# A change to a kernel

A Trainium2 kernel in raw Bass. Each change is traced through the code before it is run; then its result is given, and at the end why.

## The inputs

From the reference program:

~~~python
kernel_name = 'mk_rec_standalone_d1_rec_r8_d3ff70'
_drawn_inputs = setup_inputs
def setup_inputs(seed: int=0):
    np.random.seed(seed)
    _w = jnp.asarray
    def _rec_inputs():
        import jax
        import jax.numpy as jnp
        _rk = jax.random.key(seed)
        r_sae_features = jax.random.uniform(jax.random.fold_in(_rk, 1), (1024, 2048), jnp.float32, 0.0, 1)
        return r_sae_features
    r_sae_features = _rec_inputs()
    def _L0_rec_setup():
        import jax, jax.numpy as jnp
        import numpy as np
        B, N, D, O = (1024, 2048, 512, 512)
        key = jax.random.key(seed)
        ks = jax.random.split(key, 8)
        s = lambda k, shape, scale: jax.random.normal(k, shape, dtype=jnp.float32) * scale
        return {'sae_features': jax.random.uniform(ks[0], (B, N), dtype=jnp.float32), 'emb': s(ks[1], (N, D), 0.02), 'linear_w': s(ks[2], (O, N), 0.01), 'linear_b': s(ks[3], (O,), 0.01), 'mlp1_w': s(ks[4], (D, D), 0.04), 'mlp1_b': s(ks[5], (D,), 0.01), 'mlp2_w': s(ks[6], (O, D), 0.04), 'mlp2_b': s(ks[7], (O,), 0.01)}
    _L0_rec_all = _L0_rec_setup()
    _L0_rec_in = {k: v for k, v in _L0_rec_all.items() if k in ('emb', 'linear_w', 'linear_b', 'mlp1_w', 'mlp1_b', 'mlp2_w', 'mlp2_b')}
    del _L0_rec_all
    return {'r_sae_features': r_sae_features, 'L0_rec_emb': _L0_rec_in['emb'], 'L0_rec_linear_w': _L0_rec_in['linear_w'], 'L0_rec_linear_b': _L0_rec_in['linear_b'], 'L0_rec_mlp1_w': _L0_rec_in['mlp1_w'], 'L0_rec_mlp1_b': _L0_rec_in['mlp1_b'], 'L0_rec_mlp2_w': _L0_rec_in['mlp2_w'], 'L0_rec_mlp2_b': _L0_rec_in['mlp2_b']}
def setup_inputs(seed=0):
    import zlib
    import numpy as np
    out = dict(_drawn_inputs(seed))
    spreads = {}
    factors = {}
    for name, (base, spread) in spreads.items():
        noise = np.random.default_rng([zlib.crc32(name.encode()), seed]).standard_normal(out[name].shape)
        drawn = base * np.exp(spread * noise) if base else spread * noise
        out[name] = jnp.asarray(drawn.astype(out[name].dtype))
    for name, factor in factors.items():
        out[name] = (out[name] * factor).astype(out[name].dtype)
    return out
~~~

## The kernel

This version passes the check below. Parts that the changes do not touch are left out, as marked.

~~~python
from contextlib import ExitStack
import concourse.bass as bass
from concourse import mybir
F32 = mybir.dt.float32
F32R = mybir.dt.float32r
ALU = mybir.AluOpType
ACT = mybir.ActivationFunctionType
P = 128
PB, PA, PC, PE_, PD, PF, PG = range(7)
STEPS = 4
SL_STEPS = 7 * STEPS
A12, A21, A11, A22 = range(4)
# ... lines 13 to 15 left out
BANK_SET = {PA: 0, PB: 1, PC: 1, PE_: 0, PD: 1, PF: 0, PG: 0}
FRESH = (PA, PB, PC)
C_AT = {PB: 0, PA: 0, PD: 2, PE_: 2, PC: 6, PF: 6, PG: 4}
RING = 3
QA, QB, QE, QC, QF, QD, QG = range(7)
Q_STEPS = 7 * STEPS
Q_RING = 4
Q_FRESH = (QA, QB, QC)
MA, MC, ME, MB, MF, MD, MG = range(7)
M_BANK = {MA: 0, MC: 2, ME: 0, MB: 6, MF: 0, MD: 2, MG: 0}
# ... lines 26 to 32 stand in the diff
def build(nc, xT, emb, linT, w1T, w2T, bias, outT):
    KT, _, B = xT.shape
    D = emb.shape[2]
    DT = D // P
    NB = 512
    H = B // NB
# ... lines 39 to 45 stand in the diff
        def sem(name):
            return ctx.enter_context(nc.semaphore(name))
        RING_AT, X_AT, SIG_AT, WRAW_AT, TAU_AT, S_AT, LIN_AT = 0, 48, 112, 128, 152, 168, 184
        R12_AT, R21_AT, R11_AT = X_AT, X_AT + 16, X_AT + 32
        base = (nc.sbuf_base + 31) // 32 * 32
        ctx.enter_context(nc.sbuf_tensor("arena", [P, 200 * 256], F32))
        b_sb = ctx.enter_context(nc.sbuf_tensor("b_sb", [P, 3, DT], F32))
# ... lines 53 to 76 left out
        w2_raw = at("w2_raw", [P, DT, D], R11_AT + 8)
        w1_hi = at("w1_hi", [P, DT, D], SIG_AT, F32R)
        w1_lo = at("w1_lo", [P, DT, D], SIG_AT + 8, F32R)
        w2_hi = at("w2_hi", [P, DT, D], R21_AT + 8, F32R)
        w2_lo = at("w2_lo", [P, DT, D], RING_AT + 32, F32R)
        q_part = at("q_part", [P, 4, NB], R11_AT + 8)
        n_sum = [at("n_sum0", [P, 4, NB], R21_AT), at("n_sum1", [P, 4, NB], RING_AT + 24)]
# ... lines 84 to 86 left out
        m_at = {MA: WRAW_AT, MC: R12_AT, ME: R12_AT + 8, MB: TAU_AT, MF: RING_AT, MD: RING_AT + 8, MG: RING_AT + 16}
# ... lines 88 to 93 left out
        v_hi = at("v_hi", [P, 8, NH], RING_AT + 40, F32R)
        v_lo = at("v_lo", [P, 8, NH], WRAW_AT + 8, F32R)
        l_at = {LA: WRAW_AT, LG: TAU_AT, LC: RING_AT, LE: RING_AT + 8, LB: R12_AT + 8, LF: R12_AT, LD: RING_AT + 16}
        l_hi = [at(f"l_hi{i}", [P, 2, NB], l_at[i], F32R) for i in range(7)]
        l_lo = [at(f"l_lo{i}", [P, 2, NB], l_at[i] + 4, F32R) for i in range(7)]
        y_part = [at(f"y_part{k}", [P, 2, NB], SIG_AT + 4 * k) for k in range(3)]
        psum = ctx.enter_context(nc.psum_tensor("psum", [P, BANKS, NB], F32))
# ... lines 101 to 134 left out
        qx_lo_ready = sem("qx_lo_ready")
        qw_hi_ready = sem("qw_hi_ready")
        qw_lo_ready = sem("qw_lo_ready")
        q_step_done = sem("q_step_done")
# ... lines 139 to 143 left out
        qf_summed = sem("qf_summed")
# ... lines 145 to 158 left out
        u_ready = sem("u_ready")
        n_ready = sem("n_ready")
        t_ready = sem("t_ready")
        t_hi_ready = sem("t_hi_ready")
        t_lo_ready = sem("t_lo_ready")
        m_hi_ready = sem("m_hi_ready")
        m_lo_ready = sem("m_lo_ready")
        m_bank_summed = sem("m_bank_summed")
        m_done = sem("m_done")
        z_begun = sem("z_begun")
        z_done = sem("z_done")
# ... lines 170 to 175 stand in the diff
        v_lo_ready = sem("v_lo_ready")
        n2_ready = sem("n2_ready")
        l_hi_ready = sem("l_hi_ready")
        l_lo_ready = sem("l_lo_ready")
        l_bank_summed = sem("l_bank_summed")
        l_part_summed = sem("l_part_summed")
        l_done = sem("l_done")
        y_copied = sem("y_copied")
        y_added = [sem(f"y_added{k}") for k in range(3)]
        y_begun = sem("y_begun")
        y_ready = sem("y_ready")
        w1_hi_ready = sem("w1_hi_ready")
        w1_lo_ready = sem("w1_lo_ready")
        w2_hi_ready = sem("w2_hi_ready")
        w2_lo_ready = sem("w2_lo_ready")
# ... lines 191 to 214 left out
        def q_source(m):
            i, j = divmod(m, STEPS)
            return sig_part(j) if i == QC else x_part({QA: A11, QB: A12, QE: A11, QF: A21, QD: A12, QG: A22}[i], j)
        def f_source(p):
            i, h = divmod(p, 2)
            return {QA: f11, QB: f21, QE: f11, QC: t1, QF: f12, QD: f22, QG: f21}[i][:, 4 * h:4 * h + 4, :]
        def m_source(i):
            if i in (MA, MB, MG):
                j = {MA: 6, MB: 4, MG: 0}[i]
                return s[:, j:j + 2, :]
            k = 2 * {MC: 0, ME: 1, MF: 2, MD: 3}[i]
            return n_sum[k // 4][:, k % 4:k % 4 + 2, :]
# ... lines 227 to 234 left out
        def _(sp):
# ... lines 236 to 240 left out
            def load_w(n):
                if n >= RING and (n - RING) // STEPS in (PC, PE_):
                    sp.wait_ge(w_combined, w_combinings(n - RING))
                elif n >= RING + 2:
                    sp.wait_ge(w_lo_ready, n - RING)
                elif n == RING + 1:
                    sp.wait_ge(w1_halves_lo, 2)
                elif n == RING:
# ... lines 249 to 272 left out
            for t in range(2):
                sp.dma_start(x[:, A12 * 8 + 2 + t, :], xT[10 + t, :, 0:NB]).then_inc(x1_loaded[t], 16)
                for src, c0 in ((emb, 0), (linT, NH)):
                    sp.dma_start(w_raw[0][:, 2 + t, c0:c0 + NH], src[10 + t, :, 0:NH]).then_inc(w1_landed[t], 16)
            for n in range(2, SL_STEPS):
# ... lines 278 to 283 left out
                if n == 3:
                    sp.dma_start(b_sb[:], bias).then_inc(b_loaded, 16)
# ... lines 286 to 304 left out
            sp.wait_ge(qx_lo_ready, (QE + 1) * STEPS)
# ... lines 306 to 308 left out
            sp.wait_ge(qf_summed, 16)
            sp.dma_start(w2_raw[:], w2T.rearrange("t p n -> p t n")).then_inc(w2_loaded, 16)
            for n, (j, c0, c1) in enumerate(RESULTS):
                h, o = divmod(j, DT)
                sp.wait_ge(y_ready, n + 1)
                sp.dma_start(outT[o, :, h * NB + c0:h * NB + c1], lin[:, j, c0:c1]).then_inc(stored, 16)
            sp.wait_ge(stored, 16 * len(RESULTS))
        @block.gpsimd
        def _(gp):
            def sum_z1(j):
                gp.wait_ge(z1_begun, j + 1)
                gp.wait_ge(r_squared[A22], j + 1)
                gp.dma_start(sig_part(j), x_part(A22, j), accum_op=ALU.add).then_inc(z1_summed[j], 16)
            def sum_z3(j):
                gp.wait_ge(r_squared[A21], j + 1)
                gp.wait_ge(r_squared[A11], j + 1)
                gp.dma_start(x_part(A21, j), x_part(A11, j), accum_op=ALU.add).then_inc(z3_summed[j], 16)
            def sum_z2(j):
                gp.wait_ge(z1_summed[j], 16)
                gp.wait_ge(z3_summed[j], 16)
                gp.wait_ge(qx_lo_ready, j + 1)
                gp.dma_start(x_part(A11, j), sig_part(j), accum_op=ALU.add).then_inc(z2_summed[j], 16)
            def sum_z4(j):
                gp.wait_ge(z2_summed[j], 16)
                gp.wait_ge(qx_lo_ready, STEPS + j + 1)
                gp.dma_start(x_part(A12, j), x_part(A11, j), accum_op=ALU.add).then_inc(z4_summed[j], 16)
            def sum_t4(h):
                gp.wait_ge(t2_ready, h + 1)
                gp.wait_ge(qw_lo_ready, 2 * QB + h + 1)
                gp.dma_start(f_half(f21, h), f_half(f11, h), accum_op=ALU.add).then_inc(t4_summed[h], 16)
# ... lines 339 to 355 left out
            gp.wait_ge(q_copied, 2)
            gp.wait_ge(s_squared, 2)
            gp.dma_start(s[:, 2:4, :], q_part[:, 0:2, :], accum_op=ALU.add).then_inc(qe_summed, 16)
            gp.wait_ge(q_copied, 4)
            gp.wait_ge(s_squared, 3)
            gp.dma_start(s[:, 6:8, :], q_part[:, 2:4, :], accum_op=ALU.add).then_inc(qc_summed, 16)
            gp.wait_ge(q_copied, 6)
            gp.wait_ge(qc_summed, 16)
            gp.dma_start(s[:, 6:8, :], q_part[:, 0:2, :], accum_op=ALU.add).then_inc(qf_summed, 16)
            v11, v22 = w2_raw[:, 2:4, 0:NH], w2_raw[:, 0:2, NH:]
            gp.wait_ge(v_begun, 1)
# ... lines 367 to 379 stand in the diff
            def product(bank, sta, st, d, mov, mt, start=False, stop=False, skip=False):
                return nc.tensor.matmul(psum[:, bank, :], sta[:, st, d * P:(d + 1) * P], mov[:, mt, :],
                                        start=start, stop=stop, skip_group_check=skip)
            def three(bank, s_hi, s_lo, st, d, m_hi, m_lo, mt, start=False, stop=False, skip=False):
                product(bank, s_hi, st, d, m_hi, mt, start, skip=skip)
                product(bank, s_hi, st, d, m_lo, mt, skip=skip)
                return product(bank, s_lo, st, d, m_hi, mt, False, stop, skip=skip)
            pe.wait_ge(zeros_ready, 1)
            for _ in range(WARM_UPS):
                nc.tensor.matmul(psum[:, BANKS - 1, :], zeros[:, 0:P], zeros[:], start=True, stop=True)
            SET = BANK_SET[PB] * DT
            pe.wait_ge(x0_loaded[0], 16)
            pe.wait_ge(e0_loaded, 16)
            for d in range(2):
                mm = product(SET + d, w_raw[0], 0, d, x, A12 * 8, start=True)
            mm.then_inc(e0_used, 1)
            for n, (t, half) in enumerate(((0, 1), (1, 0), (1, 1))):
                pe.wait_ge(x0_hi_ready, t + 1)
                pe.wait_ge(w0_hi_ready, n + 1)
                for d in (2 * half, 2 * half + 1):
                    product(SET + d, sta_hi[0], t, d, mov_hi[0], t, start=t == 0)
                if t == 0:
                    pe.wait_ge(x0_lo_ready, 1)
                    for d in (2 * half, 2 * half + 1):
                        product(SET + d, sta_hi[0], t, d, mov_lo[0], t)
                pe.wait_ge(w0_lo_ready, n + 1)
                for d in (2 * half, 2 * half + 1):
                    product(SET + d, sta_lo[0], t, d, mov_hi[0], t)
                if t == 1:
                    pe.wait_ge(x0_lo_ready, 2)
                    for d in (2 * half, 2 * half + 1):
                        mm = product(SET + d, sta_hi[0], t, d, mov_lo[0], t)
            mm.then_inc(step_done, 1)
            for t in range(2):
# ... lines 414 to 421 left out
                for d in range(DT):
                    mm = product(SET + d, sta_hi[1], t, d, mov_lo[1], t)
            mm.then_inc(step_done, 1)
            for n in range(2, SL_STEPS):
# ... lines 426 to 430 left out
                for d in range(DT):
# ... lines 432 to 438 left out
                    for t in range(2):
                        mm = three(BANK_SET[i] * DT + d, sta_hi[r], sta_lo[r], t, d, mov_hi[r], mov_lo[r], t,
# ... lines 441 to 443 left out
                    if d == DT - 1:
                        mm.then_inc(step_done, 1)
                    elif j == STEPS - 1:
                        mm.then_inc(bank_summed, 1)
            for m in range(Q_STEPS):
# ... lines 449 to 453 left out
                pe.wait_ge(qx_lo_ready, m + 1)
                for d in range(2):
                    if j == 0 and i < 2:
                        pe.wait_ge(dve_evicted, dves(PD) - DT + 2 * i + d + 1)
                    elif j == 0:
                        if i == QE:
                            pe.wait_ge(q_read, d + 1)
                        elif i in (QF, QD):
                            pe.wait_ge(q_copied, {QF: 0, QD: 2}[i] + d + 1)
                        elif i == QC:
                            pe.wait_ge(u_ready, d + 1)
                        else:
                            pe.wait_ge(q_copied, 4 + d + 1)
                    for t in range(2):
                        mm = three(DT + i % 2 * 2 + d, qs_hi[p % 2], qs_lo[p % 2], m % 2 * 2 + t, d,
# ... lines 469 to 471 left out
                    if d == 1:
                        mm.then_inc(q_step_done, 1)
                    elif j == STEPS - 1:
                        mm.then_inc(q_bank_summed, 1)
            pe.wait_ge(w1_hi_ready, 1)
            pe.wait_ge(w1_lo_ready, 1)
            for i in range(7):
                pe.wait_ge(m_hi_ready, 7 if i == MG else M_SPLIT.index(i) + 1)
                pe.wait_ge(m_lo_ready, 7 if i == MG else M_SPLIT.index(i) + 1)
                if i in (MC, MF):
                    pe.wait_ge(t_hi_ready, 1 if i == MC else 2)
                    pe.wait_ge(t_lo_ready, 1 if i == MC else 2)
                if i == MB:
                    pe.wait_ge(u_ready, 4)
                for d in range(2):
                    if i in (ME, MF, MD):
                        pe.wait_ge(z_begun, {ME: 0, MD: 2, MF: 4}[i] + d + 1)
                    if i == MG:
                        pe.wait_ge(z_done, 2 + d + 1)
                    for t in range(2):
                        if i in (MA, MB, MD):
                            wt, wd = (2 if i == MA else 0) + t, d + (2 if i == MD else 0)
                            w_hi, w_lo = w1_hi, w1_lo
                        else:
                            wt, wd = 2 * {MC: 0, ME: 1, MF: 2, MG: 3}[i] + t, d
                            w_hi, w_lo = t_hi, t_lo
# ... lines 498 to 527 stand in the diff
                if i == LA:
                    pe.wait_ge(z_done, 2)
                if i == LG:
                    pe.wait_ge(u_ready, 6)
                if i == LC:
                    pe.wait_ge(z_done, 6)
                if i == LB:
# ... lines 535 to 548 stand in the diff
                            wt, wd = (2 if i == LA else 0) + t, d + (2 if i == LD else 0)
                            w_hi, w_lo = w2_hi, w2_lo
                        else:
                            wt, wd = 2 * {LC: 0, LE: 1, LF: 2, LG: 3}[i] + t, d
                            w_hi, w_lo = v_hi, v_lo
                        mm = three(L_BANK[i] + d, w_hi, w_lo, wt, wd, l_hi[i], l_lo[i], t,
                                   start=i in L_FRESH and t == 0, stop=t == 1, skip=True)
                    mm.then_inc(l_done if d == 1 else l_bank_summed, 1)
        @block.scalar
        def _(eng):
            def leading(n):
# ... lines 560 to 562 left out
                elif n > RING:
# ... lines 564 to 568 left out
                nc.scalar.copy(sta_hi[n % RING][:], w_source(n)).then_inc(w_hi_ready, 2 if n == 2 else 1)
# ... lines 570 to 575 left out
                nc.scalar.copy(mov_hi[n % RING][:], x_source(n)).then_inc(x_hi_ready, 1)
            def evict(i):
                if i == PB:
                    eng.wait_ge(b_loaded, 16)
                for d in range(DT):
# ... lines 581 to 584 left out
                    bank = psum[:, BANK_SET[i] * DT + d, :]
                    j = C_AT[i] + d % 2
                    if d < 2 and i == PG:
                        nc.scalar.activation(s[:, j, :], bank, ACT.Square).then_inc(act_evicted, 1)
                    elif d < 2:
                        nc.scalar.copy(s[:, j, :], bank).then_inc(act_evicted, 1)
                    else:
                        nc.scalar.activation(lin[:, j, :], bank, ACT.Identity, bias=b_sb[:, 0, j % DT:j % DT + 1]
# ... lines 593 to 600 left out
            def square_x(q, j):
                if q == A12:
                    eng.wait_ge(r12_loaded[j], 16)
                elif q == A11:
                    eng.wait_ge(r11_loaded[j], 16)
                elif q == A21:
# ... lines 607 to 614 left out
            def m_leading(i):
                if i == MA:
                    eng.wait_ge(qf_summed, 16)
                    eng.wait_ge(qw_lo_ready, 2 * (QD + 1))
                elif i == MC:
                    eng.wait_ge(n_ready, 1)
                    eng.wait_ge(qx_lo_ready, (QD + 1) * STEPS)
# ... lines 622 to 629 stand in the diff
            def t_leading(half):
                eng.wait_ge(t_ready, 2 * (half + 1))
                nc.scalar.copy(t_hi[:, 4 * half:4 * half + 4, :], t_raw[:, 4 * half:4 * half + 4, :]
                               ).then_inc(t_hi_ready, 1)
            def begin_z(i, z):
                for d in range(2):
                    if d == 0:
# ... lines 637 to 639 left out
                    nc.scalar.copy(z[:, d, :], psum[:, M_BANK[i] + d, :]).then_inc(z_begun, 1)
            def hidden(n, source):
                j = H_ORDER[n]
                o = j % DT
                if n // 2 != 2:
                    i = {0: LG, 1: LA, 3: LB}[n // 2]
                    nc.scalar.activation(l_hi[i][:, n % 2, :], source, ACT.Relu, bias=b_sb[:, 1, o:o + 1], scale=0.5
                                         ).then_inc(hid_hi_ready, 1)
                nc.scalar.activation(s[:, j, :], source, ACT.Relu, bias=b_sb[:, 1, o:o + 1], scale=0.5
                                     ).then_inc(hid_ready, 1)
            def begin_v():
                eng.wait_ge(t_ready, 4)
                eng.wait_ge(w1_lo_ready, 1)
                v12, v21, v22 = w2_raw[:, 2:4, NH:], w2_raw[:, 0:2, 0:NH], w2_raw[:, 0:2, NH:]
                nc.scalar.mul(v_raw[:, 0:2, :], v12, -1.0).then_inc(v_begun, 1)
# ... lines 655 to 660 stand in the diff
                nc.scalar.copy(v_hi[:, 4 * half:4 * half + 4, :], v_raw[:, 4 * half:4 * half + 4, :]
# ... lines 662 to 681 stand in the diff
                if h == 0:
                    if p < 2:
                        eng.wait_ge(step_done, SL_STEPS - 1)
                    else:
                        eng.wait_ge(q_step_done, 2 * (p - 1))
                    half = p % 2
                    if i in (QA, QB, QD):
                        eng.wait_ge(f_squared[{QA: 0, QB: 2, QD: 3}[i]], half + 1)
                    elif i == QG:
                        eng.wait_ge(t4_summed[half], 16)
                    elif i == QE:
                        eng.wait_ge(t2_ready, half + 1)
                    elif i == QC:
                        eng.wait_ge(t1_ready, half + 1)
                    else:
                        eng.wait_ge(t3_ready, half + 1)
                    if i in (QD, QG):
                        nc.scalar.mul(qs_hi[p % 2][:], f_source(p), -1.0).then_inc(qw_hi_ready, 1)
                    else:
                        nc.scalar.copy(qs_hi[p % 2][:], f_source(p)).then_inc(qw_hi_ready, 1)
                if m < 2:
                    eng.wait_ge(step_done, SL_STEPS - 2)
                elif m < Q_RING:
                    eng.wait_ge(step_done, SL_STEPS)
                else:
                    eng.wait_ge(q_step_done, m - Q_RING + 1)
                if i in (QA, QB, QG):
                    eng.wait_ge(r_squared[{QA: A11, QB: A12, QG: A22}[i]], j + 1)
                else:
                    eng.wait_ge({QE: z2_summed, QC: z1_summed, QF: z3_summed, QD: z4_summed}[i][j], 16)
                nc.scalar.copy(qm_hi[m % Q_RING][:], q_source(m)).then_inc(qx_hi_ready, 1)
            def q_copy(i):
                for j in (2, 3):
                    eng.wait_ge(z4_summed[j], 16)
                eng.wait_ge(qx_lo_ready, (QE + 1) * STEPS)
                for d in range(2):
                    if d == 0:
                        eng.wait_ge(q_bank_summed, i + 1)
                    else:
                        eng.wait_ge(q_step_done, (i + 1) * STEPS)
                    bank = psum[:, DT + i % 2 * 2 + d, :]
                    if i == QE:
                        nc.scalar.copy(q_part[:, d, :], bank).then_inc(q_copied, 1)
                    elif i == QC:
                        nc.scalar.mul(q_part[:, 2 + d, :], bank, -1.0).then_inc(q_copied, 1)
                    else:
                        eng.wait_ge(qe_summed, 16)
                        nc.scalar.mul(q_part[:, d, :], bank, -1.0).then_inc(q_copied, 1)
# ... lines 730 to 733 left out
            nc.scalar.copy(sta_hi[0][:, 0, NH:], w_raw[0][:, 0, NH:]).then_inc(w0_hi_ready, 1)
            eng.wait_ge(e1_loaded, 16)
            nc.scalar.copy(sta_hi[0][:, 1, 0:NH], w_raw[0][:, 1, 0:NH]).then_inc(w0_hi_ready, 1)
            eng.wait_ge(l1_loaded, 16)
            nc.scalar.copy(sta_hi[0][:, 1, NH:], w_raw[0][:, 1, NH:]).then_inc(w0_hi_ready, 1)
            for t in range(2):
                eng.wait_ge(w1_landed[t], 32)
                nc.scalar.copy(sta_hi[1][:, t, :], w_raw[0][:, 2 + t, :]).then_inc(w1_halves_hi, 1)
            eng.wait_ge(x_loaded[A12][2], 16)
            nc.scalar.copy(mov_hi[2][:], x_source(2)).then_inc(x_hi_ready, 2)
# ... lines 744 to 766 left out
            for m in range(Q_STEPS):
# ... lines 768 to 778 left out
                    square_f(f21, 2, 1)
                if m == 5:
                    square_f(f12, 1, 1)
                if m == 6:
                    square_f(f22, 3, 1)
                if m == 10:
# ... lines 785 to 796 stand in the diff
                    eng.wait_ge(qx_lo_ready, (QC + 1) * STEPS)
                    eng.wait_ge(w1_loaded, 16)
# ... lines 799 to 819 stand in the diff
                if n < 6:
                    eng.wait_ge(z_done, n + 1)
                    hidden(n, (z11, z22, z12)[n // 2][:, n % 2, :])
                else:
                    if n == 6:
                        eng.wait_ge(m_bank_summed, MG + 1)
# ... lines 826 to 838 stand in the diff
                i, j = divmod(n, STEPS)
                if i == PC:
                    dve.wait_ge(x_loaded[A21][j], 16)
                    dve.wait_ge(x_loaded[A22][j], 16)
                    nc.vector.tensor_tensor(sig_part(j), x_part(A21, j), x_part(A22, j), ALU.add
                                            ).then_inc(x_combined, 1)
                if i == PE_:
                    dve.wait_ge(x_loaded[A11][j], 16)
                    nc.vector.tensor_tensor(sig_part(j), sig_part(j), x_part(A11, j), ALU.subtract
                                            ).then_inc(x_combined, 1)
                if i == PD:
                    nc.vector.tensor_tensor(x_part(A12, j), x_part(A12, j), sig_part(j), ALU.subtract
                                            ).then_inc(x_combined, 1)
                if i == PF:
                    nc.vector.tensor_tensor(x_part(A11, j), x_part(A11, j), x_part(A21, j), ALU.subtract
                                            ).then_inc(x_combined, 1)
            def combine_w(n):
# ... lines 856 to 861 left out
                elif i == PE_:
                    out, a, b = tau_part(j), w_part(n, 0), tau_part(j)
                elif i == PF:
# ... lines 865 to 867 left out
                nc.vector.tensor_tensor(out, a, b, ALU.subtract).then_inc(w_combined, 1)
            def rest_w(n, source):
                dve.wait_ge(w_hi_ready, n)
                nc.vector.tensor_tensor(sta_lo[n % RING][:], source, sta_hi[n % RING][:].bitcast(F32), ALU.subtract
                                        ).then_inc(w_lo_ready, 2 if n == 2 else 1)
            def rest_x(n, source):
                dve.wait_ge(x_hi_ready, n)
                nc.vector.tensor_tensor(mov_lo[n % RING][:], source, mov_hi[n % RING][:].bitcast(F32), ALU.subtract
                                        ).then_inc(x_lo_ready, 2 if n == 2 else 1)
            def evict(i, d):
# ... lines 878 to 884 left out
                nc.vector.tensor_tensor(to, to, psum[:, BANK_SET[i] * DT + d, :], ALU.add
                                        ).then_inc(dve_evicted, 1)
            def q_rest_w(p):
                dve.wait_ge(qw_hi_ready, p + 1)
                hi = qs_hi[p % 2][:].bitcast(F32)
                if p // 2 in (QD, QG):
                    nc.vector.scalar_tensor_tensor(out=qs_lo[p % 2][:], in0=f_source(p), scalar=-1.0, in1=hi,
                                                   op0=ALU.mult, op1=ALU.subtract).then_inc(qw_lo_ready, 1)
                else:
                    nc.vector.tensor_tensor(qs_lo[p % 2][:], f_source(p), hi, ALU.subtract).then_inc(qw_lo_ready, 1)
            def q_rest_x(m):
                dve.wait_ge(qx_hi_ready, m + 1)
                nc.vector.tensor_tensor(qm_lo[m % Q_RING][:], q_source(m), qm_hi[m % Q_RING][:].bitcast(F32),
                                        ALU.subtract).then_inc(qx_lo_ready, 1)
            def q_evict(i, d):
                if d == 0:
                    dve.wait_ge(q_bank_summed, i + 1)
                else:
                    dve.wait_ge(q_step_done, (i + 1) * STEPS)
# ... lines 904 to 910 left out
                mm = nc.vector.tensor_tensor(s[:, j, :], s[:, j, :], psum[:, DT + i % 2 * 2 + d, :],
                                             ALU.add if i in (QD, QG) else ALU.subtract)
                if i in (QB, QD, QG):
                    mm.then_inc(u_ready, 1)
                else:
                    mm.then_inc(q_read, 1)
            def sum_n(k):
                n = [n_sum[i // 2][:, 2 * (i % 2):2 * (i % 2) + 2, :] for i in range(4)]
                u00, u01, u10, u11 = [s[:, 2 * i:2 * i + 2, :] for i in range(4)]
                out, a, b, op = ((n[0], u01, u00, ALU.add), (n[1], n[0], u11, ALU.subtract),
                                 (n[2], u11, u01, ALU.subtract), (n[3], u10, n[1], ALU.subtract))[k]
                nc.vector.tensor_tensor(out, a, b, op).then_inc(n_ready, 1)
            def sum_t(k):
# ... lines 924 to 930 left out
                nc.vector.tensor_tensor(out, a, b, ALU.subtract).then_inc(t_ready, 1)
            def m_rest(i):
                dve.wait_ge(m_hi_ready, M_SPLIT.index(i) + 1)
                nc.vector.tensor_tensor(m_lo[i][:], m_source(i), m_hi[i][:].bitcast(F32), ALU.subtract
                                        ).then_inc(m_lo_ready, 1)
            def t_rest(half):
                dve.wait_ge(t_hi_ready, half + 1)
                part = slice(4 * half, 4 * half + 4)
                nc.vector.tensor_tensor(t_lo[:, part, :], t_raw[:, part, :], t_hi[:, part, :].bitcast(F32), ALU.subtract
                                        ).then_inc(t_lo_ready, 1)
            def end_z(i, z, begun):
                dve.wait_ge(z_begun, begun)
                for d in range(2):
# ... lines 944 to 947 left out
                    nc.vector.tensor_tensor(z[:, d, :], z[:, d, :], psum[:, M_BANK[i] + d, :], ALU.add
                                            ).then_inc(z_done, 1)
            def sum_n2(k):
                n = [n_sum[i // 2][:, 2 * (i % 2):2 * (i % 2) + 2, :] for i in range(4)]
                h00, h01, h10, h11 = [s[:, 2 * i:2 * i + 2, :] for i in range(4)]
                out, a, b, op = ((n[0], h11, h10, ALU.add), (n[1], n[0], h01, ALU.subtract),
                                 (n[2], h01, h11, ALU.subtract), (n[3], n[1], h00, ALU.subtract))[k]
                dve.wait_ge(hid_ready, 8 if k == 3 else 6)
                if k in (1, 3):
                    dve.wait_ge(n2_ready, {1: 1, 3: 2}[k])
                nc.vector.tensor_tensor(out, a, b, op).then_inc(n2_ready, 1)
            def hid_rest(k):
                i, j, tiles = ((LG, 4, 2), (LA, 2, 4), (LB, 0, 8))[k]
                dve.wait_ge(hid_hi_ready, 2 * k + 2)
                dve.wait_ge(hid_ready, tiles)
                nc.vector.tensor_tensor(l_lo[i][:], s[:, j:j + 2, :], l_hi[i][:].bitcast(F32), ALU.subtract
                                        ).then_inc(hid_lo_ready, 1)
            def v_rest(half):
                dve.wait_ge(v_hi_ready, 2 - half)
                part = slice(4 * half, 4 * half + 4)
# ... lines 968 to 981 stand in the diff
            def first_x_hi(t):
                dve.wait_ge(x0_loaded[t], 16)
                nc.vector.tensor_copy(mov_hi[0][:, t, :], x[:, A12 * 8 + t, :]).then_inc(x0_hi_ready, 1)
            def first_x_lo(t):
                dve.wait_ge(x0_hi_ready, t + 1)
                nc.vector.tensor_tensor(mov_lo[0][:, t, :], x[:, A12 * 8 + t, :], mov_hi[0][:, t, :].bitcast(F32),
                                        ALU.subtract).then_inc(x0_lo_ready, 1)
            def first_w_lo(n, t, c0, c1):
                dve.wait_ge(w0_hi_ready, n)
                nc.vector.tensor_tensor(sta_lo[0][:, t, c0:c1], w_raw[0][:, t, c0:c1],
                                        sta_hi[0][:, t, c0:c1].bitcast(F32), ALU.subtract).then_inc(w0_lo_ready, 1)
# ... lines 993 to 999 left out
            for t in range(2):
# ... lines 1001 to 1003 left out
                nc.vector.tensor_tensor(sta_lo[1][:, t, :], w_raw[0][:, 2 + t, :], sta_hi[1][:, t, :].bitcast(F32),
                                        ALU.subtract).then_inc(w1_halves_lo, 1)
                dve.wait_ge(x1_hi_ready, t + 1)
                nc.vector.tensor_tensor(mov_lo[1][:, t, :], x[:, A12 * 8 + 2 + t, :], mov_hi[1][:, t, :].bitcast(F32),
                                        ALU.subtract).then_inc(x1_lo_ready, 1)
# ... lines 1009 to 1029 left out
            def sum_t1(h):
                dve.wait_ge(f_squared[0], h + 1)
                dve.wait_ge(f_squared[1], h + 1)
                nc.vector.tensor_tensor(f_half(t1, h), f_half(f11, h), f_half(f12, h), ALU.add).then_inc(t1_ready, 1)
            def sum_t2(h):
# ... lines 1035 to 1037 left out
                nc.vector.tensor_tensor(f_half(f11, h), f_half(f22, h), f_half(t1, h), ALU.subtract
                                        ).then_inc(t2_ready, 1)
            def sum_t3(h):
                nc.vector.tensor_tensor(f_half(f12, h), f_half(f12, h), f_half(f22, h), ALU.subtract
                                        ).then_inc(t3_ready, 1)
            for m in range(Q_STEPS):
                if m in (4, 7):
                    sum_t1(m // 7)
                if m in (5, 8):
                    sum_t2(m // 8)
                if m in (13, 14):
# ... lines 1049 to 1056 stand in the diff
                i, j = divmod(m - 5, STEPS)
                if i >= 0 and j < 2 and i not in (QE, QC, QF):
                    q_evict(i, j)
                if m == 20:
                    dve.wait_ge(w1_hi_ready, 1)
                    nc.vector.tensor_tensor(w1_lo[:], w1_raw[:], w1_hi[:].bitcast(F32), ALU.subtract
                                            ).then_inc(w1_lo_ready, 1)
            m_rest(MA)
            dve.wait_ge(u_ready, 4)
            sum_n(0)
            dve.wait_ge(n_ready, 1)
            dve.wait_ge(qf_summed, 16)
            sum_n(1)
            m_rest(MC)
# ... lines 1071 to 1080 stand in the diff
            end_z(MB, z11, 2)
            m_rest(MD)
            dve.wait_ge(q_step_done, Q_STEPS)
            w2_rest(0)
            end_z(MF, z22, 4)
            dve.wait_ge(t_lo_ready, 2)
            v_rest(1)
# ... lines 1088 to 1133 stand in the diff
    import concourse.bacc as bacc
    from concourse.bass_utils import run_bass_kernel_spmd
    def tiled(a):
        a = np.ascontiguousarray(a)
        return a.reshape(a.shape[0] // P, P, a.shape[1])
    x = np.asarray(r_sae_features)
    biases = np.stack([np.asarray(b) for b in (L0_rec_linear_b, L0_rec_mlp1_b, L0_rec_mlp2_b)])
    O = biases.shape[1]
    arrays = {
# ... lines 1143 to 1147 left out
        "bias": np.ascontiguousarray(biases.reshape(3, O // P, P).transpose(2, 0, 1)),
# ... lines 1149 to 1155 left out
~~~

## The check

Each version is built for the chip and then run in the instruction-level simulator with its race detector on. The run must end, and the outputs must be finite and agree with the reference within bounds. A version can fail by a data race, a semaphore race, a deadlock, NaN or inf, wrong values, a read of memory that it has not written, or a refusal by the build. The simulator fills memory that was never written with NaN and refuses most reads of bytes that still belong to an earlier tile.

## Change 1, to the kernel above

~~~diff
--- before.py
+++ after.py
@@ -26,7 +26,7 @@
 M_FRESH = (MA, MC, MB)
 M_SPLIT = (MA, MC, ME, MG, MB, MF, MD)
 H_ORDER = (4, 5, 2, 3, 6, 7, 0, 1)
-LA, LG, LC, LE, LB, LF, LD = range(7)
+LG, LA, LC, LE, LD, LF, LB = range(7)
 L_BANK = {LA: 6, LG: 4, LC: 2, LE: 6, LB: 0, LF: 6, LD: 2}
 L_FRESH = (LA, LG, LC, LB)
 L_LAST = 4
@@ -39,7 +39,7 @@
     BANKS = DT * H
     NH = D // 2
     assert BANKS == 8 and H == 2 and KT == 16 and DT == 4
-    RESULTS = [(j, 0, NB) for j in (0, 1, 4, 6, 5, 7, 2)] + [(3, 0, NB // 2), (3, NB // 2, NB)]
+    RESULTS = [(j, 0, NB) for j in (2, 3, 4, 6, 5, 7, 0)] + [(1, 0, NB // 2), (1, NB // 2, NB)]
     WARM_UPS = 7
     KB = 1024
     with ExitStack() as ctx:
@@ -170,6 +170,10 @@
         hid_ready = sem("hid_ready")
         hid_hi_ready = sem("hid_hi_ready")
         hid_lo_ready = sem("hid_lo_ready")
+        n3_begun = sem("n3_begun")
+        n3_summed = sem("n3_summed")
+        n32_begun = sem("n32_begun")
+        n32_summed = sem("n32_summed")
         v_begun = sem("v_begun")
         v_summed = [sem(f"v_summed{k}") for k in range(4)]
         v_hi_ready = sem("v_hi_ready")
@@ -367,13 +371,19 @@
             gp.dma_start(v_raw[:, 0:2, :], v11, accum_op=ALU.add).then_inc(v_summed[0], 16)
             gp.wait_ge(v_begun, 3)
             gp.dma_start(v_raw[:, 4:6, :], v22, accum_op=ALU.add).then_inc(v_summed[2], 16)
+            gp.wait_ge(n3_begun, 1)
+            gp.wait_ge(qf_summed, 16)
+            gp.dma_start(n_sum[1][:, 0:2, :], s[:, 6:8, :], accum_op=ALU.add).then_inc(n3_summed, 16)
             gp.wait_ge(v_summed[0], 16)
             gp.dma_start(v_raw[:, 2:4, :], v_raw[:, 0:2, :], accum_op=ALU.add).then_inc(v_summed[1], 16)
             gp.wait_ge(v_begun, 4)
             gp.wait_ge(v_summed[1], 16)
             gp.dma_start(v_raw[:, 6:8, :], v_raw[:, 2:4, :], accum_op=ALU.add).then_inc(v_summed[3], 16)
-            for k, j in enumerate((0, 4, 6)):
-                gp.wait_ge(y_copied, (2, 4, 7)[k])
+            gp.wait_ge(n32_begun, 1)
+            gp.wait_ge(hid_ready, 4)
+            gp.dma_start(n_sum[1][:, 0:2, :], s[:, 2:4, :], accum_op=ALU.add).then_inc(n32_summed, 16)
+            for k, j in enumerate((4, 0, 6)):
+                gp.wait_ge(y_copied, 2 * k + 2)
                 gp.dma_start(lin[:, j:j + 2, :], y_part[k][:], accum_op=ALU.add).then_inc(y_added[k], 16)
         @block.tensor
         def _(pe):
@@ -498,30 +508,26 @@
                         mm = three(M_BANK[i] + d, w_hi, w_lo, wt, wd, m_hi[i], m_lo[i], t,
                                    start=i in M_FRESH and t == 0, stop=t == 1, skip=i not in M_FRESH)
                     mm.then_inc(m_done if d == 1 else m_bank_summed, 1)
-            def last_halves(i):
+            def last_halves():
                 for half in range(2):
                     c0, c1 = half * NH, (half + 1) * NH
-                    if i == LC and half == 1:
-                        pe.wait_ge(y_copied, 3)
                     for t in range(2):
-                        wt, wd = (t, 3) if i == LD else (t, 1)
-                        hi, lo = (w2_hi, w2_lo) if i == LD else (v_hi, v_lo)
-                        for n, (a, b) in enumerate(((hi, l_hi[i]), (hi, l_lo[i]), (lo, l_hi[i]))):
-                            mm = nc.tensor.matmul(psum[:, L_LAST if half else L_BANK[i] + 1, c0:c1],
-                                                  a[:, wt, wd * P:(wd + 1) * P], b[:, t, c0:c1],
-                                                  start=i == LC and t == 0 and n == 0, stop=t == 1 and n == 2,
+                        for n, (a, b) in enumerate(((w2_hi, l_hi[LB]), (w2_hi, l_lo[LB]), (w2_lo, l_hi[LB]))):
+                            mm = nc.tensor.matmul(psum[:, L_LAST if half else L_BANK[LB] + 1, c0:c1],
+                                                  a[:, t, P:2 * P], b[:, t, c0:c1],
+                                                  start=t == 0 and n == 0, stop=t == 1 and n == 2,
                                                   skip_group_check=True)
                     mm.then_inc(l_done if half else l_part_summed, 1)
             pe.wait_ge(w2_hi_ready, 1)
             for i in range(7):
                 if i in (LA, LB, LD):
-                    pe.wait_ge(w2_lo_ready, {LA: 1, LB: 2, LD: 3}[i])
+                    pe.wait_ge(w2_lo_ready, {LA: 1, LD: 2, LB: 3}[i])
                 if i in (LA, LG, LB):
                     pe.wait_ge(hid_hi_ready, {LG: 2, LA: 4, LB: 6}[i])
                     pe.wait_ge(hid_lo_ready, {LG: 1, LA: 2, LB: 3}[i])
                 else:
-                    pe.wait_ge(l_hi_ready, {LC: 1, LE: 2, LF: 3, LD: 4}[i])
-                    pe.wait_ge(l_lo_ready, {LC: 1, LE: 2, LF: 3, LD: 4}[i])
+                    pe.wait_ge(l_hi_ready, {LC: 1, LE: 2, LD: 3, LF: 4}[i])
+                    pe.wait_ge(l_lo_ready, {LC: 1, LE: 2, LD: 3, LF: 4}[i])
                 if i in (LG, LC):
                     pe.wait_ge(v_hi_ready, 1 if i == LG else 2)
                     pe.wait_ge(v_lo_ready, 1 if i == LG else 2)
@@ -535,14 +541,15 @@
                     pe.wait_ge(hid_ready, 8)
                     pe.wait_ge(hid_hi_ready, 6)
                 if i == LD:
-                    pe.wait_ge(y_copied, 7)
+                    pe.wait_ge(y_copied, 6)
                 for d in range(2):
                     if i == LE:
-                        pe.wait_ge(y_copied, d + 1)
+                        pe.wait_ge(y_copied, 2 + d + 1)
                     if i == LF:
                         pe.wait_ge(y_begun, d + 1)
-                    if d == 1 and i in (LC, LD):
-                        last_halves(i)
+                    if d == 1 and i == LB:
+                        pe.wait_ge(y_copied, 1)
+                        last_halves()
                         continue
                     for t in range(2):
                         if i in (LA, LB, LD):
@@ -622,8 +629,10 @@
                 elif i == MB:
                     eng.wait_ge(u_ready, 6)
                     eng.wait_ge(qw_lo_ready, 2 * (QG + 1))
-                elif i in (ME, MF, MD):
-                    eng.wait_ge(n_ready, {ME: 2, MF: 3, MD: 4}[i])
+                elif i == MF:
+                    eng.wait_ge(n3_summed, 16)
+                elif i in (ME, MD):
+                    eng.wait_ge(n_ready, {ME: 2, MD: 3}[i])
                 if i == MG:
                     eng.wait_ge(q_step_done, Q_STEPS)
                 nc.scalar.copy(m_hi[i][:], m_source(i)).then_inc(m_hi_ready, 1)
@@ -655,6 +664,10 @@
                 nc.scalar.copy(v_raw[:, 2:4, :], v22).then_inc(v_begun, 1)
                 nc.scalar.mul(v_raw[:, 4:6, :], v12, -1.0).then_inc(v_begun, 1)
                 nc.scalar.mul(v_raw[:, 6:8, :], v21, -1.0).then_inc(v_begun, 1)
+            def begin_n3():
+                eng.wait_ge(u_ready, 4)
+                eng.wait_ge(q_step_done, Q_STEPS - 2)
+                nc.scalar.mul(n_sum[1][:, 0:2, :], s[:, 2:4, :], -1.0).then_inc(n3_begun, 1)
             def v_leading(half):
                 eng.wait_ge(v_summed[2 * half], 16)
                 eng.wait_ge(v_summed[2 * half + 1], 16)
@@ -662,20 +675,24 @@
                                ).then_inc(v_hi_ready, 1)
             def l_leading(i):
                 k = {LC: 0, LE: 1, LF: 2, LD: 3}[i]
-                eng.wait_ge(n2_ready, k + 1)
+                if i == LF:
+                    eng.wait_ge(n32_summed, 16)
+                else:
+                    eng.wait_ge(n2_ready, {LC: 1, LE: 2, LD: 3}[i])
                 nc.scalar.copy(l_hi[i][:], n_sum[k // 2][:, 2 * (k % 2):2 * (k % 2) + 2, :]).then_inc(l_hi_ready, 1)
+            def begin_n32():
+                eng.wait_ge(m_lo_ready, M_SPLIT.index(MF) + 1)
+                nc.scalar.mul(n_sum[1][:, 0:2, :], s[:, 6:8, :], -1.0).then_inc(n32_begun, 1)
             def y_copy(k):
-                i = (LA, LG, LC)[k]
+                i = (LG, LA, LC)[k]
                 o = 2 * (k // 2)
                 scale = -1.0 if i in (LG, LC) else 1.0
                 eng.wait_ge(l_bank_summed, i + 1)
                 nc.scalar.activation(y_part[k][:, 0, :], psum[:, L_BANK[i], :], ACT.Identity,
                                      bias=b_sb[:, 2, o:o + 1], scale=scale).then_inc(y_copied, 1)
                 eng.wait_ge(l_done, i + 1)
-                for bank, c0, c1 in (((L_BANK[i] + 1, 0, NH), (L_LAST, NH, NB)) if i == LC else
-                                     ((L_BANK[i] + 1, 0, NB),)):
-                    nc.scalar.activation(y_part[k][:, 1, c0:c1], psum[:, bank, c0:c1], ACT.Identity,
-                                         bias=b_sb[:, 2, o + 1:o + 2], scale=scale).then_inc(y_copied, 1)
+                nc.scalar.activation(y_part[k][:, 1, :], psum[:, L_BANK[i] + 1, :], ACT.Identity,
+                                     bias=b_sb[:, 2, o + 1:o + 2], scale=scale).then_inc(y_copied, 1)
             def q_leading(m):
                 i, j = divmod(m, STEPS)
                 p, h = divmod(m, 2)
@@ -785,12 +802,14 @@
                     evict(PG)
                 if m == 12:
                     square_sum(PF)
-                if m == 26:
-                    m_leading(MA)
+                if m == 25:
                     eng.wait_ge(t4_summed[0], 16)
                     eng.wait_ge(t4_summed[1], 16)
                     eng.wait_ge(qw_lo_ready, 2 * (QE + 1))
                     t_leading(0)
+                    t_leading(1)
+                if m == 26:
+                    m_leading(MA)
                 if m in (15, 19, 23):
                     q_copy({15: QE, 19: QC, 23: QF}[m])
                 if m == 19:
@@ -799,21 +818,21 @@
                     nc.scalar.copy(w1_hi[:], w1_raw[:]).then_inc(w1_hi_ready, 1)
             eng.wait_ge(w2_loaded, 16)
             begin_v()
-            eng.wait_ge(qx_lo_ready, (QF + 1) * STEPS)
-            nc.scalar.copy(w2_hi[:], w2_raw[:]).then_inc(w2_hi_ready, 1)
+            begin_n3()
             m_leading(MC)
             m_leading(ME)
             m_leading(MG)
+            eng.wait_ge(qx_lo_ready, (QF + 1) * STEPS)
+            nc.scalar.copy(w2_hi[:], w2_raw[:]).then_inc(w2_hi_ready, 1)
             begin_z(MA, z11)
             m_leading(MB)
-            t_leading(1)
             begin_z(MC, z22)
             m_leading(MF)
             v_leading(1)
             v_leading(0)
             begin_z(ME, z12)
             m_leading(MD)
-            eng.wait_ge(n_ready, 4)
+            eng.wait_ge(n_ready, 3)
             eng.wait_ge(m_lo_ready, M_SPLIT.index(MB) + 1)
             eng.wait_ge(m_done, MB + 1)
             for n in range(BANKS):
@@ -826,13 +845,15 @@
                     else:
                         eng.wait_ge(m_done, MG + 1)
                     hidden(n, psum[:, M_BANK[MG] + n % 2, :])
-            l_leading(LC)
+                if n == 6:
+                    l_leading(LC)
+            begin_n32()
+            y_copy(0)
             l_leading(LE)
-            y_copy(0)
+            y_copy(1)
+            l_leading(LD)
+            y_copy(2)
             l_leading(LF)
-            y_copy(1)
-            y_copy(2)
-            l_leading(LD)
         @block.vector
         def _(dve):
             def combine_x(n):
@@ -968,14 +989,14 @@
                 nc.vector.tensor_tensor(v_lo[:, part, :], v_raw[:, part, :], v_hi[:, part, :].bitcast(F32), ALU.subtract
                                         ).then_inc(v_lo_ready, 1)
             def w2_rest(k):
-                t0, c0 = ((2, 0), (0, 0), (0, NH))[k]
+                t0, c0 = ((2, 0), (0, NH), (0, 0))[k]
                 dve.wait_ge(w2_hi_ready, 1)
                 nc.vector.tensor_tensor(w2_lo[:, t0:t0 + 2, c0:c0 + NH], w2_raw[:, t0:t0 + 2, c0:c0 + NH],
                                         w2_hi[:, t0:t0 + 2, c0:c0 + NH].bitcast(F32), ALU.subtract
                                         ).then_inc(w2_lo_ready, 1)
             def l_rest(i):
                 k = {LC: 0, LE: 1, LF: 2, LD: 3}[i]
-                dve.wait_ge(l_hi_ready, k + 1)
+                dve.wait_ge(l_hi_ready, {LC: 1, LE: 2, LD: 3, LF: 4}[i])
                 nc.vector.tensor_tensor(l_lo[i][:], n_sum[k // 2][:, 2 * (k % 2):2 * (k % 2) + 2, :],
                                         l_hi[i][:].bitcast(F32), ALU.subtract).then_inc(l_lo_ready, 1)
             nc.vector.memset(zeros[:], 0.0).then_inc(zeros_ready, 1)
@@ -1049,8 +1070,11 @@
                     sum_t3(m - 13)
                 if m in (18, 19, 22, 23):
                     sum_t({18: 0, 19: 1, 22: 2, 23: 3}[m])
+                if m == 26:
+                    dve.wait_ge(q_step_done, (QF + 1) * STEPS)
+                    t_rest(0)
                 if m == 27:
-                    t_rest(0)
+                    t_rest(1)
                 if m % 2 == 0:
                     q_rest_w(m // 2)
                 q_rest_x(m)
@@ -1071,10 +1095,8 @@
             q_evict(QG, 0)
             q_evict(QG, 1)
             m_rest(ME)
-            sum_n(2)
             m_rest(MG)
             m_rest(MB)
-            t_rest(1)
             m_rest(MF)
             dve.wait_ge(u_ready, 6)
             sum_n(3)
@@ -1088,46 +1110,48 @@
             hid_rest(0)
             end_z(MD, z12, 6)
             hid_rest(1)
+            sum_n2(0)
             v_rest(0)
-            sum_n2(0)
+            l_rest(LC)
             sum_n2(1)
-            l_rest(LC)
-            sum_n2(2)
+            sum_n2(3)
             l_rest(LE)
             w2_rest(1)
-            hid_rest(2)
-            sum_n2(3)
-            l_rest(LF)
-            w2_rest(2)
             l_rest(LD)
-            dve.wait_ge(l_bank_summed, LE + 1)
-            for d in range(2):
-                if d == 1:
+            def begin_y(d):
+                if d == 0:
+                    dve.wait_ge(l_bank_summed, LE + 1)
+                else:
                     dve.wait_ge(l_done, LE + 1)
                 nc.vector.scalar_tensor_tensor(out=lin[:, 2 + d, :], in0=psum[:, L_BANK[LE] + d, :],
                                                scalar=b_sb[:, 2, 2 + d:3 + d], in1=lin[:, 2 + d, :],
                                                op0=ALU.add, op1=ALU.add).then_inc(y_begun, 1)
+            begin_y(0)
+            hid_rest(2)
+            begin_y(1)
+            l_rest(LF)
+            w2_rest(2)
             def result(j, bank, c0, c1, op):
                 if j // 2 != 1:
-                    dve.wait_ge(y_added[{0: 0, 2: 1, 3: 2}[j // 2]], 16)
+                    dve.wait_ge(y_added[{2: 0, 0: 1, 3: 2}[j // 2]], 16)
                 nc.vector.tensor_tensor(lin[:, j, c0:c1], lin[:, j, c0:c1], psum[:, bank, c0:c1], op
                                         ).then_inc(y_ready, 1)
-            dve.wait_ge(l_bank_summed, LB + 1)
-            result(0, L_BANK[LB], 0, NB, ALU.add)
-            dve.wait_ge(l_done, LB + 1)
-            result(1, L_BANK[LB] + 1, 0, NB, ALU.add)
+            dve.wait_ge(l_bank_summed, LD + 1)
+            result(2, L_BANK[LD], 0, NB, ALU.subtract)
+            dve.wait_ge(l_done, LD + 1)
+            result(3, L_BANK[LD] + 1, 0, NB, ALU.subtract)
             dve.wait_ge(l_bank_summed, LF + 1)
             result(4, L_BANK[LF], 0, NB, ALU.add)
             result(6, L_BANK[LF], 0, NB, ALU.add)
             dve.wait_ge(l_done, LF + 1)
             result(5, L_BANK[LF] + 1, 0, NB, ALU.add)
             result(7, L_BANK[LF] + 1, 0, NB, ALU.add)
-            dve.wait_ge(l_bank_summed, LD + 1)
-            result(2, L_BANK[LD], 0, NB, ALU.subtract)
-            dve.wait_ge(l_part_summed, 2)
-            result(3, L_BANK[LD] + 1, 0, NH, ALU.subtract)
-            dve.wait_ge(l_done, LD + 1)
-            result(3, L_LAST, NH, NB, ALU.subtract)
+            dve.wait_ge(l_bank_summed, LB + 1)
+            result(0, L_BANK[LB], 0, NB, ALU.add)
+            dve.wait_ge(l_part_summed, 1)
+            result(1, L_BANK[LB] + 1, 0, NH, ALU.add)
+            dve.wait_ge(l_done, LB + 1)
+            result(1, L_LAST, NH, NB, ALU.add)
 def kernel(r_sae_features, L0_rec_emb, L0_rec_linear_w, L0_rec_linear_b, L0_rec_mlp1_w, L0_rec_mlp1_b,
            L0_rec_mlp2_w, L0_rec_mlp2_b):
     import numpy as np
~~~

### Trace

1. Diff by hunk.
- The L names become LG 0, LA 1, LC 2, LE 3, LD 4, LF 5, LB 6. `L_BANK`, `L_FRESH` and `L_LAST` are unchanged.
- RESULTS order becomes 2, 3, 4, 6, 5, 7, 0, then two halves of 1.
- There are four new semaphores: n3_begun, n3_summed, n32_begun, n32_summed.
- GpSimd gains two accumulating DMAs into `n_sum[1][:, 0:2, :]`, and the y sums run over (4, 0, 6).
- On PE, `last_halves` serves LB only, and the w2_lo, l_hi, l_lo and y_copied waits are renumbered.
- On Scalar, `begin_n3` and `begin_n32` are new, t_leading moves to m = 25, w2_hi moves later, and the l_leading and y_copy order changes.
- On Vector, t_rest moves to m = 26 and 27, `sum_n(2)` and `sum_n2(2)` go, w2_rest parts 1 and 2 swap, and the tail is reordered with `begin_y`.

2. First new sum. Does it hold the old value? The old `n[2]` was u11 - u01. `begin_n3` writes -s[2:4] and the DMA adds s[6:8], so the value is the same. The Scalar waits `u_ready, 4`, as sum_n(0) does for u01. GpSimd waits `n3_begun, 1` and `qf_summed, 16`, which completes u11. MF then waits `n3_summed, 16`.

3. Are the destination bytes free? n_sum1 starts at RING_AT + 24 and its first half covers 24..28 KiB. The Q ring placement is left out. The waits `step_done, SL_STEPS - 2` for m < 2 and `SL_STEPS` for later slots suggest that qm slots 0 and 1 replace ring slot 1 (16..32). Slot 1 is last used by step 25, and `q_step_done, Q_STEPS - 2` is 26, which means steps 0..25 are done. This fits, as far as the printed lines go.

4. n_ready now counts sum_n(0), (1), (3) as 1, 2, 3. ME waits 2, MD waits 3, and the wait before hidden is 3. sum_n(3) reads n[1]; m_rest(ME) before it waits for the ME copy, which waited n_ready 2. Hidden later overwrites s[6:8], which the n3 DMA read; the Scalar waited n3_summed in m_leading(MF), so that is ordered.

5. Second sum. `begin_n32` waits m_lo_ready 6, so both MF readers are finished. It reads s[6:8], which the Scalar itself wrote in hidden(4) and (5). l_leading(LC) came first with n2_ready 1, and sum_n2(0) waited hid_ready 6, so a semaphore chain exists. The DMA adds s[2:4] after hid_ready 4, giving h01 - h11, the former `n[2]`. LF waits n32_summed.

6. t_leading(1) at m = 25 waits t_ready 4, given by sum_t at m = 22 and 23. Both t4_summed entries and qw_lo_ready 6 stand before it, covering both halves of f11. t_rest(0) waits q_step_done 20, and t_rest(1) follows. The placement of t_hi and t_lo is left out. No cycle appears, because none of these depends on Q steps 26 and 27.

7. GpSimd order. begin_v gives all four v_begun before begin_n3, and begin_n3 waits for no v sum, so the n3 waits hold v_summed[1] and v_summed[3] only until begin_n3 has run. n32_begun is waited on after v_summed[3] is issued, while v_leading needs only the earlier DMAs. The queue cannot cycle.

8. PE banks. LG uses 4 and 5 after u_ready 6, and LA uses 6 and 7 after z_done 2. LC uses 2 and 3 after z_done 6. LE adds on 6 and 7 with `y_copied, 2 + d + 1`, which is 3 and 4, exactly LA's copies. LD adds on 2 and 3 at y_copied 6, LC's copies. LF adds on 6 and 7 at y_begun 1 and 2. LB is fresh on 0 and 1 after hid_ready 8.

9. last_halves: half 0 goes to bank 1 columns 0..255 and half 1 to bank 4 columns 256..511. Each starts with first_mm, which clears bits over its whole bank. LG's bank 4 was copied at y_copied 1, and LE already waited beyond that. The weights `a[:, t, P:2 * P]` are wt = t, wd = 1, correct for LB.

10. Weights: w2_rest(1) now makes tiles 0..1, columns NH.., which LD needs at w2_lo_ready 2. w2_rest(2) makes columns 0..NH for LB at 3. l_hi and l_lo counts are LC 1, LE 2, LD 3, LF 4 on all three engines. n2_ready for sum_n2(3) is 3, as LD waits.

11. Values. y_part 0, 1, 2 hold LG, LA, LC for lin 4, 0, 6, with bias offsets 0, 0, 2. `{2: 0, 0: 1, 3: 2}` matches. lin[2:4] takes the LE bank plus bias, less LC + LD. RESULTS matches the y_ready order. The arithmetic is right.

12. Blocking in the tail. Scalar: hidden 7, begin_n32, y_copy(0), LE, y_copy(1), LD, y_copy(2), LF. Vector: l_rest(LE), w2_rest(1), l_rest(LD), begin_y(0), hid_rest(2), begin_y(1), l_rest(LF), w2_rest(2). begin_y needs LE, which needs l_lo 2 and y_copied 4, none behind begin_y. LF needs y_begun 2 and l_lo 4, both reached. There is no deadlock.

13. Which waits went with the move of result(2) and result(3)? begin_y writes lin[:, 2 + d, :] on Vector and result(2) and (3) read the same bytes there. The Trainium skill (VectorE page) says the DRAIN does not make a same-engine read-after-write safe, and the compiler treats such a pair as needing a semaphore. In the old order LD came after LF on PE, and LF waits `y_begun, d + 1`. The old `l_bank_summed, LD + 1` therefore carried proof that begin_y had completed.

14. Now LD is 4 and LF is 5. LD waits y_copied 6, w2_lo 2, l_hi 3 and l_lo 3, none of which follows y_begun. result(2) waits `l_bank_summed, LD + 1` = 5, and result(3) waits `l_done, LD + 1` = 5. Could another wait carry it? hid_rest(2) waits hidden's counts; l_rest(LF) waits l_hi 4, whose Scalar copy waits n32_summed only; w2_rest(2) waits w2_hi. None passes through y_begun. Semaphores therefore leave lin[2] and lin[3] unordered between write and read.

15. Do intervening operations excuse it? The page measured that one intervening DVE operation removes the stale read, so the numbers may be right. A detector working from semaphores would still report it. The kernel guards some of its own-engine dependences explicitly: `dve.wait_ge(n_ready, 1)`, `dve.wait_ge(x0_hi_ready, t + 1)`, `dve.wait_ge(t_lo_ready, 2)`.

16. Weighing: the values, banks, counts and queues hold. The one gap is begin_y to result(2) and (3), formerly closed through LF and now open on every schedule. Whether the detector counts a same-engine pair with operations between is uncertain, which leaves a real chance of a pass. The forecast is a data race on lin[:, 2:4, :].

Verdict before the run: it fails with a data race (chance of passing: 42 in 100).

### Result

The version failed with a data race.

~~~text
RaceCondition: Single-core race (core 0)
READ(lin_67) without proper synchronization with prior op WRITE(lin_67) which is DVE instruction #202, but this READ is only synchronized with DVE instructions through #201.
Prior Instruction I-2850 : DVE TensorScalarPtr wait:S[l_bank_summed]>=4 out=[dt.float32@lin_67_set+1024:[[4096, 128], [1, 512]]] in=[dt.float32@psum_set+3072:[[4096, 128], [1, 512]], dt.float32@b_sb_set+10:[[12, 128], [1, 1]], dt.float32@lin_67_set+1024:[[4096, 128], [1, 512]]] op0=AluOpType.add reverse0=False op1=AluOpType.add reverse1=False apply_transpose=False is_tensor_scalar_addr=False is_scalar_tensor_tensor=True is_tensor_tensor_scan=False negate_second_output=False  update:S[y_begun]++1
Current Instruction I-2861 : DVE TensorTensor wait:S[l_bank_summed]>=5 out=[dt.float32@lin_67_set+1024:[[4096, 128], [1, 512]]] in=[dt.float32@lin_67_set+1024:[[4096, 128], [1, 512]], dt.float32@psum_set+1024:[[4096, 128], [1, 512]]] op=AluOpType.subtract  update:S[y_ready]++1
~~~

## Trying a fix

Steps 13 and 14 found it. The message's DVE write #202 is `begin_y(0)` on `lin[:, 2]`, waiting `l_bank_summed` 4; the reader is `result(2)`, waiting 5, and proof reaches only #201. `lin[:, 3]` has the same gap. A wait for `y_begun` 2 covers both.

~~~diff
--- before.py
+++ after.py
@@ -1137,4 +1137,5 @@
                 nc.vector.tensor_tensor(lin[:, j, c0:c1], lin[:, j, c0:c1], psum[:, bank, c0:c1], op
                                         ).then_inc(y_ready, 1)
+            dve.wait_ge(y_begun, 2)
             dve.wait_ge(l_bank_summed, LD + 1)
             result(2, L_BANK[LD], 0, NB, ALU.subtract)
~~~

Both `begin_y` calls stand earlier in the Vector queue and give exactly two increments of `y_begun`, so the wait is met and orders both writes before `result(2)` and `result(3)`. It adds no cycle, since LE depends on neither result. The final count also leaves no later increment to race with it. The remaining risk is a second race hidden by this one, perhaps in the new n3 sum or the left-out placements of t_hi and t_lo. Chance of passing: 87 in 100.

The patched version passed the check.

The run confirms that `dve.wait_ge(y_begun, 2)` closes the reported pair and that nothing hidden behind it fails the check; the patched version was not run on a chip. It does not test the `result(3)` pair alone. The patch cures the fault and keeps the whole change. `result(2)` itself needs only count 1; count 2 is what `result(3)` needs, and `begin_y(1)`, which gives it, already stands before both in the Vector queue.

## Why change 1 failed

The deciding rule, shown by the message, is that the place in the Vector queue does not order a read after a write there; a semaphore chain or an explicit drain must. Before the change LD was the last product on PE, behind LF and its `y_begun, d + 1` waits, so LD's count carried both increments to the reader.

A chip would likely be unharmed. Four DVE operations stand between `begin_y(0)` and `result(2)`, and the Trainium skill (VectorE page) measured that one intervening operation removes the stale read. The same page says the compiler wants a semaphore for such a pair.

The trace in hindsight. The forecast was right, by the real cause. Steps 13 and 14 decided it, and both hold.

The result settles step 15's doubt: the detector reports a same-engine pair even with DVE operations between. The `result(3)` pair is likely open too, but the run names only the first.

Step 3 guessed the Q ring's placement, and step 6 left the place of t_hi and t_lo open. Both rest on left-out lines. The patched version passed with those placements unchanged, so the check found no fault there.

To carry over. When a change reorders products on PE, list for each later reader which earlier write its semaphore wait proved only through PE's old order. Include read-after-write pairs on one VectorE queue, such as a partial result begun and finished there.
